# A change to a kernel

A Trainium2 kernel in raw Bass for eight cores. Each change is traced through the code before it is run; then its result is given, and at the end why.

## The inputs

From the reference program:

~~~python
kernel_name = 'mk_seq_postln_d1_jaxref_1024_4cdcf6'
def setup_inputs(seed: int = 0):
    np.random.seed(seed)
    _w = jnp.asarray
    def _L0_attn_setup():
        import jax, jax.numpy as jnp
        import numpy as np
        D_MODEL = 1024
        N_HEADS = 16
        def get_freqs(seq, n_dim):
            inv = 1.0 / 10000.0 ** (jnp.arange(0, n_dim, 2, dtype=jnp.float32) / n_dim)
            pos = jnp.arange(seq, dtype=jnp.float32)
            return pos[:, None] * inv[None, :]
        def rope(x, freq):
            xf = x.astype(jnp.float32)
            x1 = xf[..., 0::2]
            x2 = xf[..., 1::2]
            cos = jnp.cos(freq)[None, :, None, :]
            sin = jnp.sin(freq)[None, :, None, :]
            r1 = x1 * cos - x2 * sin
            r2 = x1 * sin + x2 * cos
            out = jnp.stack([r1, r2], axis=-1).reshape(x.shape)
            return out.astype(x.dtype)
        key = jax.random.key(seed)
        k1, k2, k3, k4, k5 = jax.random.split(key, 5)
        batch, seq = (2, 2048)
        x = jax.random.normal(k1, (batch, seq, D_MODEL), dtype=jnp.float16)
        scale = jnp.float16(0.02)
        qw = jax.random.normal(k2, (D_MODEL, D_MODEL), dtype=jnp.float16) * scale
        kw = jax.random.normal(k3, (D_MODEL, D_MODEL), dtype=jnp.float16) * scale
        vw = jax.random.normal(k4, (D_MODEL, D_MODEL), dtype=jnp.float16) * scale
        ow = jax.random.normal(k5, (D_MODEL, D_MODEL), dtype=jnp.float16) * scale
        return {'x': x, 'qw': qw, 'kw': kw, 'vw': vw, 'ow': ow}
    _L0_attn_in = _L0_attn_setup()
    def _L0_ffn_setup():
        import jax, jax.numpy as jnp
        import numpy as np
        H = 1024
        I = 4096
        E = 4
        LN_EPS = 1e-12
        def _layer_norm(x, gamma, beta, eps=LN_EPS):
            mu = jnp.mean(x, axis=-1, keepdims=True)
            var = jnp.mean(jnp.square(x - mu), axis=-1, keepdims=True)
            return (x - mu) * jax.lax.rsqrt(var + eps) * gamma + beta
        key = jax.random.key(seed)
        ks = jax.random.split(key, 8)
        B, S = (4, 512)
        scale = 0.02
        return {'hidden_states': jax.random.normal(ks[0], (B, S, H), jnp.float32), 'W_router': jax.random.normal(ks[1], (H, E), jnp.float32) * scale, 'W1': jax.random.normal(ks[2], (E, H, I), jnp.float32) * scale, 'b1': jax.random.normal(ks[3], (E, I), jnp.float32) * scale, 'Wo': jax.random.normal(ks[4], (I, H), jnp.float32) * scale, 'bo': jax.random.normal(ks[5], (H,), jnp.float32) * scale, 'ln_gamma': jnp.ones((H,), jnp.float32), 'ln_beta': jnp.zeros((H,), jnp.float32)}
    _L0_ffn_in = _L0_ffn_setup()
    _d = {
        "L0_attn_x": _L0_attn_in["x"],
        "L0_attn_qw": _L0_attn_in["qw"],
        "L0_attn_kw": _L0_attn_in["kw"],
        "L0_attn_vw": _L0_attn_in["vw"],
        "L0_attn_ow": _L0_attn_in["ow"],
        "L0_ffn_W_router": _L0_ffn_in["W_router"],
        "L0_ffn_W1": _L0_ffn_in["W1"],
        "L0_ffn_b1": _L0_ffn_in["b1"],
        "L0_ffn_Wo": _L0_ffn_in["Wo"],
        "L0_ffn_bo": _L0_ffn_in["bo"],
        "L0_ffn_ln_gamma": _L0_ffn_in["ln_gamma"],
        "L0_ffn_ln_beta": _L0_ffn_in["ln_beta"],
    }
    _x0 = _d["L0_attn_x"]
    _d["L0_attn_x"] = jax.random.normal(jax.random.fold_in(jax.random.key(seed), 1), (16, 2048, 1024), dtype=_x0.dtype)
    del _x0
    return _d
~~~

## The kernel

This version passes the check below. Parts that the changes do not touch are left out, as marked.

~~~python
import numpy as np
import concourse.bass as bass
import concourse.mybir as mybir
from concourse.bass_utils import run_bass_kernel_spmd
F32 = mybir.dt.float32
F16 = mybir.dt.float16
I32 = mybir.dt.int32
U8 = mybir.dt.uint8
AF = mybir.ActivationFunctionType
ALU = mybir.AluOpType
AX = mybir.AxisListType
D = 1024
S = 2048
NSEQ = 2
T = NSEQ * S
NT = T // 128
NH = 16
NCH = 8
TG = 512
# ... lines 20 to 22 left out
NE = 4
# ... lines 24 to 29 left out
NBIG = 16
NSMALL = 3
NB = NBIG + NSMALL
NST = 2 * NBIG + NSMALL
SLOTS = 128 * NST
CAP = 212832
FREE0 = 3072
E0 = FREE0 + 65536 + 24960 + 16640
E1 = E0 + 36864
class Region:
    def __init__(self, nc, base, lo, hi):
        self.nc, self.base, self.at, self.hi = nc, base, lo, hi
    def alloc(self, name, shape, dtype):
        per_part = int(np.prod(shape[1:])) * mybir.dt.size(dtype)
        h = self.nc.alloc_sbuf_tensor_at(name, list(shape), dtype, offset=self.base + self.at)
        self.at += (per_part + 31) // 32 * 32
        assert self.at <= self.hi, (name, self.at, self.hi)
        return h
def build():
    nc = bass.Bass("TRN2", target_bir_lowering=False)
    xT_d = nc.dram_tensor("xT", [D, T], F16, kind="ExternalInput").ap()
    xrows_d = nc.dram_tensor("xrows", [T, D], F16, kind="ExternalInput").ap()
    qw_d = nc.dram_tensor("qwq", [4, 128, NCH * 256], F16, kind="ExternalInput").ap()
    kw_d = nc.dram_tensor("kwq", [4, 128, NCH * 256], F16, kind="ExternalInput").ap()
    vw_d = nc.dram_tensor("vwh", [2, 128, NCH * 512], F16, kind="ExternalInput").ap()
    ow_d = nc.dram_tensor("oww", [D, D], F16, kind="ExternalInput").ap()
    wrb_d = nc.dram_tensor("wrb", [128, NE * D], F32, kind="ExternalInput").ap()
# ... lines 57 to 63 left out
    x1f_d = nc.dram_tensor("x1f", [T, D], F32, kind="Internal").ap()
    sums_d = nc.dram_tensor("sums", [2, 1024], F32, kind="Internal").ap()
    rec_d = nc.dram_tensor("recs", [2, 1024], F32, kind="Internal").ap()
    gd_d = nc.dram_tensor("gd", [NST, 128, NIC, 2, 128], F16, kind="Internal").ap()
# ... lines 68 to 78 left out
    parts = [("first", np.array([4.0, 3.0, 2.0, 1.0])), ("c256", 256.0 * np.arange(1, 17)),
# ... lines 80 to 82 left out
             ("p1", pp[:, None] + 1), ("past", pp[:, None] + 128 * np.arange(NST) + 1 + T), ("zero", np.zeros(1))]
# ... lines 84 to 92 left out
    backing = nc.alloc_sbuf_tensor("backing", [128, CAP], U8)
    base = nc.lookup_mloc(backing).addr
    RP = Region(nc, base, 0, FREE0)
    attc_s = RP.alloc("attc", [128, 640], F16)
    id16_s, id64_s, mskt_s, mskq_s, ones_s = (attc_s[:, 128 * i:128 * i + 128] for i in range(5))
    id32_s = RP.alloc("id32", [128, 128], F32)
# ... lines 99 to 101 left out
    idg_s = RP.alloc("idg", [128, NST], I32)
    ids_s = RP.alloc("ids", [128, NST], I32)
    bexp_s = RP.alloc("bexp", [128, NB], I32)
    mxc_s = [RP.alloc(f"mxc{i}", [128, 32], F32) for i in range(2)]
    negc_s = RP.alloc("negc", [128, 8], F16)
    sm_in = [RP.alloc(f"smin{i}", [128, 8], F32) for i in range(2)]
    sm_rc = [RP.alloc(f"smrc{i}", [128, 8], F32) for i in range(2)]
# ... lines 109 to 117 stand in the diff
    rt1_s = RX.alloc("rt1", [128, 2 * TG], F32)
    rt2_s = RX.alloc("rt2", [128, 2 * TG], F32)
    vst_s = [RX.alloc(f"vst{i}", [128, 512], F16) for i in range(2)]
    RX = Region(nc, base, E1, CAP)
    xts_s += [RX.alloc(f"xts{i}", [128, NCH * TG], F16) for i in range(1, NTG)]
    wqk_s += [[RX.alloc(f"w{n}1", [128, NCH * 256], F16) for n in "qk"]]
    ccs_s = RX.alloc("ccs", [128, S], F32)
    sss_s = RX.alloc("sss", [128, S], F32)
    ro_s = [RX.alloc(f"ro{n}", [128, 2 * S], F16) for n in "qk"]
    RE = Region(nc, base, E0, E1)
    e32_s = [RE.alloc(f"e32_{i}", [128, 1024], F32) for i in range(3)]
# ... lines 129 to 135 stand in the diff
    sq16a_s = RE.alloc("sq16a", [128, D], F16)
    t32_s = RE.alloc("t32", [128, TG], F32)
    athi_s = [RE.alloc(f"athi{p}", [128, TG], F16) for p in range(NP)]
    atlo_s = [RE.alloc(f"atlo{p}", [128, TG], F16) for p in range(NP)]
    ow_s = RE.alloc("ow", [128, NP * D], F16)
    xrow_s = [RE.alloc(f"xrow{i}", [128, D], F16) for i in range(2)]
    z_s = [RE.alloc(f"z{i}", [128, D], F32) for i in range(2)]
    RF = Region(nc, base, FREE0, CAP)
    X0 = RF.at
    xh_s = RF.alloc("xh", [128, NCH * SLOTS], F16)
    XL0 = RF.at
    xl_s = RF.alloc("xl", [128, NCH * SLOTS], F16)
# ... lines 148 to 151 left out
    X1 = RF.at
    w1t_s = [[RF.alloc(f"w1t{i}_{k}", [128, NE * 128], F16) for k in range(16)]
             for i in range(2)]
    stage_s = [RF.alloc(f"stage{i}", [128, 1024], F32) for i in range(2)]
    rows_s = [RF.alloc(f"rows{i}", [128, D], F32) for i in range(2)]
    G0 = RF.at
# ... lines 158 to 170 stand in the diff
    ohh_s = RR.alloc("ohh", [128, NT * NE], F16)
    tot_s = RR.alloc("tot", [128, NT * NE], F32)
    cum_s = RR.alloc("cum", [128, NT * NE], F32)
    rk_s = RR.alloc("rk", [128, NT * NE], F32)
    wk_s = RR.alloc("wk", [128, NT * NE], F32)
    sm_s = RR.alloc("sm", [128, 256], F32)
    cmp_s = RR.alloc("cmp", [128, 64], F32)
    be_s = RR.alloc("be", [128, NB * NE], F32)
    bw_s = RR.alloc("bw", [128, NB * NE], F32)
    slotf_s = RR.alloc("slotf", [128, NT], F32)
    sloti_s = RR.alloc("sloti", [128, 3 * NT], I32)
    hl_s = RR.alloc("hl", [128, 2 * NT], F32)
    ohl_s = RR.alloc("ohl", [128, NT * 128], F16)
    eq_s = RR.alloc("eq", [128, NT * NST], F32)
# ... lines 185 to 190 stand in the diff
    woh_s = RW.alloc("woh", [128, NIC * D], F16)
    wol_s = RW.alloc("wol", [128, NIC * D], F16)
    y_s = [RW.alloc(f"y{i}", [128, D], F32) for i in range(2)]
    sq16_s = RW.alloc("sq16", [128, D], F16)
    gt_s = [nc.alloc_sbuf_tensor_at(f"gt{i}", [128, NIC * 256], F16,
                                    offset=base + X1 + i * 16384) for i in range(2)]
    gam_s, bet_s = [nc.alloc_sbuf_tensor_at(n, [128, D], F32,
                                            offset=base + X1 + 32768 + i * 4096)
                    for i, n in enumerate(("gams", "bets"))]
    bo_s = nc.alloc_sbuf_tensor_at("bos", [128, D], F32, offset=base + G0)
    PA = nc.alloc_psum_tensor("PA", [128, 2048], F32)
    PB = nc.alloc_psum_tensor("PB", [128, 1024], F32)
    PC = nc.alloc_psum_tensor("PC", [128, 1024], F32)
    def sem(name):
        return nc.alloc_semaphore(name=f"sem_{name}")
    d_const = sem("d_const")
    d_xts = [sem(f"d_xts{i}") for i in range(NTG)]
    d_cs = [sem(f"d_cs{i}") for i in range(NTG)]
    d_ow, d_wv = sem("d_ow"), sem("d_wv")
    d_wqk = [sem(f"d_wqk{i}") for i in range(2)]
    d_ro = [sem(f"d_ro{i}") for i in range(2)]
    d_xrow = [sem(f"d_xrow{i}") for i in range(2)]
# ... lines 213 to 220 stand in the diff
    d_tail, d_bo = sem("d_tail"), sem("d_bo")
    d_out = [sem(f"d_out{i}") for i in range(2)]
    k_eps = sem("k_eps")
    proj_t, rope_rd, rope_v = sem("proj_t"), sem("rope_rd"), sem("rope_v")
    vproj_t, vev_s, vf_k, vone_v = sem("vproj_t"), sem("vev_s"), sem("vf_k"), sem("vone_v")
    mx_t, mx_v, negc_v, crow_t, crow_k = (sem("mx_t"), sem("mx_v"), sem("negc_v"), sem("crow_t"),
                                          sem("crow_k"))
    sc_t, exp_s, hi_s, lo_p, pv_t = (
        sem("sc_t"), sem("exp_s"), sem("hi_s"), sem("lo_p"), sem("pv_t"))
    raw_k, rc_v, mul_p, ath_p, atl_p = (sem("raw_k"), sem("rc_v"), sem("mul_p"), sem("ath_p"),
                                        sem("atl_p"))
    ow_t, z_v, ms_s, var_v, rt_s, x1_v = (sem("ow_t"), sem("z_v"), sem("ms_s"), sem("var_v"),
                                          sem("rt_s"), sem("x1_v"))
    lg_v, oh_v, rank_t, bin_v, rh_v, id_t, id_v = (
        sem("lg_v"), sem("oh_v"), sem("rank_t"), sem("bin_v"), sem("rh_v"), sem("id_t"),
        sem("id_v"))
    tr_t, trh_s, trl_v = sem("tr_t"), sem("trh_s"), sem("trl_v")
    slh_s, sll_v, ff_t, gel_s, gh_s, gl_v = (sem("slh_s"), sem("sll_v"), sem("ff_t"),
                                             sem("gel_s"), sem("gh_s"), sem("gl_v"))
    woh_k, wol_k, joint_t, y_t = sem("woh_k"), sem("wol_k"), sem("joint_t"), sem("y_t")
    xb_p, rb_p = sem("xb_p"), sem("rb_p")
    tz_v, tms_s, tvar_v, trt_s, ty_v, oms_s, ovar_v, ort_s, out_v = (
        sem("tz_v"), sem("tms_s"), sem("tvar_v"), sem("trt_s"), sem("ty_v"), sem("oms_s"),
        sem("ovar_v"), sem("ort_s"), sem("out_v"))
    from concourse.bass_core_rust import IndirectOffsetOnAxis
# ... lines 246 to 270 left out
    for g in range(NGR):
        for i in range(n_units(g)):
# ... lines 273 to 277 left out
            for a, k in WHEN[g, i]:
                if k == n_units(a) - 1:
                    LAST_AT[a] = m - 1
                    assert m + 3 <= unit0(0, a)
    assert taken == 320
    def ready(g, i, after):
        return [a for a, m in LAST_AT.items() if m == unit0(0, g) + i - after]
    def next_unit(g, i):
        return (g, i + 1) if i + 1 < n_units(g) else (g + 1, 0)
# ... lines 287 to 292 stand in the diff
    def bin_tiles(b):
        return [2 * b, 2 * b + 1] if b < NBIG else [NBIG + b]
    def bin_cols(b):
        return (256 * b, 256) if b < NBIG else (256 * NBIG + 128 * (b - NBIG), 128)
    NG = NIC * NB
    def sync_prog(E):
        for dst, srcp in ((attc_s, att_d.ap()), (id32_s, id32_d.ap())):
            E.dma_start(out=dst[:], in_=srcp).then_inc(d_const, 16)
        def xts_load(s, tg):
            c = s * S + tg * TG
            E.dma_start(out=xts_s[tg][:].rearrange("p (d t) -> p d t", d=NCH),
                        in_=xT_d[:, c:c + TG].rearrange("(d p) t -> p d t", p=128)
                        ).then_inc(d_xts[tg], 16)
        def angles(tg):
            for dst, srcp in ((ccs_s, cc_d.ap()), (sss_s, ss_d.ap())):
                E.dma_start(out=dst[:, tg * TG:(tg + 1) * TG],
                            in_=srcp[:, tg * TG:(tg + 1) * TG]).then_inc(d_cs[tg], 16)
        def wqk_load(s, qd):
            if 4 * s + qd >= 2:
                E.wait_ge(proj_t, 32 * s + 8 * (qd - 1))
            for w, src in enumerate((qw_d, kw_d)):
                E.dma_start(out=wqk_s[qd % 2][w][:], in_=src[qd]).then_inc(d_wqk[qd % 2], 16)
# ... lines 315 to 320 left out
        def x1_out(s, k):
            for t in range(s * 16 + 4 * k, s * 16 + 4 * k + 4):
                E.wait_ge(x1_v, t + 1)
                E.dma_start(out=x1f_d[t * 128:(t + 1) * 128, :],
                            in_=z_s[t % 2][:]).then_inc(d_x1st[t % 2], 16)
        def rotated_out(s, qd, w):
            n = (s * 4 + qd) * 2 + w
            E.wait_ge(rope_v, 4 * (n + 1))
            for j in range(2):
                dst = (qT_s, kT_s)[w][2 * qd + j]
# ... lines 331 to 355 left out
                        ).then_inc(d_bc, 16)
        def residual_rows(s, k, half):
            for tt in (2 * half, 2 * half + 1):
                t = s * 16 + 4 * k + tt
                if t >= 2:
# ... lines 361 to 366 stand in the diff
            else:
                for i in range(2):
                    E.wait_ge(d_x1st[i], 16 * 8 * s)
                E.wait_ge(ow_t, 16 * s)
            for tg in range(NTG):
                if tg:
# ... lines 373 to 378 stand in the diff
                    rotated_out(s, qd - 1, 1)
                    wqk_load(s, qd + 1)
# ... lines 381 to 386 stand in the diff
            E.wait_ge(vproj_t, 32 * (s + 1))
            for w in range(2):
                E.wait_ge(d_ro[w], 16 * 32 * (s + 1))
            E.dma_start(out=ow_s[:].rearrange("p (d t) -> p d t", d=NP),
                        in_=ow_d.rearrange("(d p) t -> p d t", p=128)).then_inc(d_ow, 16)
            for g in range(NGR):
# ... lines 393 to 399 left out
                elif g == NGR - 1:
                    if s + 1 < NSEQ:
# ... lines 402 to 404 left out
        for i in range(2):
            E.wait_ge(d_x1st[i], 16 * 8 * NSEQ)
        E.wait_ge(ow_t, 16 * NSEQ)
        E.wait_ge(z_v, 16 * NSEQ)
        for dst, srcp in ((wrb_s, wrb_d), (b1_s, b1_d), (kc_s, kc_d.ap()), (tri_s, tri_d.ap())):
            E.dma_start(out=dst[:], in_=srcp).then_inc(d_rc, 16)
        def w1_load(k):
            if k >= 2:
                E.wait_ge(sll_v, 2 * (k - 1))
# ... lines 414 to 424 stand in the diff
            last = (8 * q + 7) * NB + 1
            for i in range(3):
                E.wait_ge(d_gst[i], 16 * ((last - i) // 3 + 1))
            if q < 2:
                E.wait_ge(ff_t, NG if q else (NIC - 1) * NB)
# ... lines 430 to 435 left out
        def g_load(st):
            b = st // 2 if st < 2 * NBIG else st - NBIG
            last = (NIC - 1) * NB + b
# ... lines 439 to 457 left out
        for dst, srcp in ((gam_s, gam_d), (bet_s, bet_d)):
            E.dma_start(out=dst[:], in_=srcp).then_inc(d_tail, 16)
        for st in range(4, NST):
            g_load(st)
    def pool_prog(E):
        def lows(s, g, kt):
            n = unit0(s, g) + kt
            if split(n):
# ... lines 466 to 471 left out
                E.tensor_tensor(both(elo_s[a % 3])[:, :, c0:512], both(e32_s[a % 3])[:, :, c0:512],
                                both(ehi_s[a % 3])[:, :, c0:512], ALU.subtract).then_inc(lo_p, 1)
        def normalize(s, g, step):
            G, p = group(s, g), g % NP
            raw = raw_s[G % 3]
            if step == 0:
# ... lines 478 to 480 left out
                E.tensor_tensor(t32_s[0:64, :], raw[0:64, 0:512], bc_s[:, 0:512], ALU.mult)
            elif step == 1:
                E.drain()
                E.tensor_tensor(t32_s[64:128, :], raw[0:64, 512:1024], bc_s[:, 512:1024],
                                ALU.mult).then_inc(mul_p, 1)
# ... lines 486 to 490 left out
            else:
                E.wait_ge(ath_p, G + 1)
                E.tensor_tensor(atlo_s[p][:], t32_s[:], athi_s[p][:],
                                ALU.subtract).then_inc(atl_p, 1)
        for s in range(NSEQ):
            E.wait_ge(vproj_t, 32 * (s + 1))
            E.wait_ge(rope_v, 32 * (s + 1))
            for g in range(NGR):
                for kt in range(n_units(g)):
                    lows(s, g, kt)
                    if kt < 4 and g >= 3:
                        normalize(s, g - 3, kt)
                if g == NGR - 1:
                    for a in (g - 2, g - 1, g):
                        for step in range(4):
# ... lines 506 to 517 stand in the diff
            t0, n = bin_tiles(b)[0], len(bin_tiles(b))
            E.wait_ge(gl_v, G + 1)
            E.dma_start(out=gd_d[t0:t0 + n, :, ic].rearrange("t p h c -> p t (h c)"),
                        in_=gst_s[G % 3][:, 0:256 * n].rearrange("p (t x) -> p t x", t=n)
                        ).then_inc(d_gst[G % 3], 16)
# ... lines 523 to 534 stand in the diff
        E.dma_start(out=bo_s[:], in_=bo_d).then_inc(d_bo, 16)
        E.wait_ge(ff_t, NG)
        E.wait_ge(d_tail, 32)
        E.wait_ge(d_bo, 16)
        def out_scatter(st):
            E.wait_ge(out_v, st + 1)
            E.indirect_dma_start(
                out_d[:, :], IndirectOffsetOnAxis(ids_s[:, st:st + 1], 0),
                y_s[st % 2][:], None).then_inc(d_out[st % 2], 16)
        for st in range(NST):
            if st >= 2:
                E.wait_ge(ty_v, st - 1)
# ... lines 547 to 558 stand in the diff
        out_scatter(NST - 1)
        for i in range(2):
            E.wait_ge(d_out[i], 16 * ((NST - i + 1) // 2))
    def tensor_prog(E):
        E.wait_ge(d_const, 16 * 2)
        def qk_task(s, qd, w, tg):
            u = s * 32 + qd * 8 + w * 4 + tg
            ps = PA[:, (u % 2) * 1024:(u % 2) * 1024 + 1024]
            if w == 0 and tg == 0:
                E.wait_ge(d_wqk[qd % 2], 32 * (2 * s + qd // 2 + 1))
            if qd == 0 and w == 0:
                E.wait_ge(d_xts[tg], 16 * (s + 1))
            if u >= 2:
                E.wait_ge(rope_rd, u - 1)
            for dc in range(NCH):
                rhs = xts_s[tg][:, dc * TG:(dc + 1) * TG]
                for eo in range(2):
                    mm = E.matmul(ps[:, eo * 512:(eo + 1) * 512],
                                  wqk_s[qd % 2][w][:, dc * 256 + eo * 128:dc * 256 + eo * 128 + 128],
                                  rhs, start=(dc == 0), stop=(dc == NCH - 1))
            mm.then_inc(proj_t, 1)
        def v_task(s, half, tt):
            u = s * 32 + half * 16 + tt
            ps = PB[:, (u % 2) * 512:(u % 2) * 512 + 512]
# ... lines 583 to 586 left out
            for dc in range(NCH):
                c = dc * TG + tt % 4 * 128
# ... lines 589 to 610 left out
        def shift_rows(s, g):
# ... lines 612 to 615 left out
            for h in range(2):
                for j in range(4):
                    mm = E.matmul(PB[96:97, 512 * h + 128 * j:512 * h + 128 * j + 128],
# ... lines 619 to 621 left out
        def scores(s, g, kt):
# ... lines 623 to 637 left out
            for h in range(2):
                mm = E.matmul(ps[:, h * 512 + c0:h * 512 + 512], ones_s[64 * h:64 * h + 1, :],
                              crow_s[G % 3][64 * h:64 * h + 1, c0:512], start=False,
# ... lines 641 to 673 left out
        def output_part(tt, ps, pairs):
            for c in pairs:
                for lo in range(2):
                    at = (atlo_s if lo else athi_s)[c][:, tt * 128:(tt + 1) * 128]
                    for jg in range(2):
                        mm = E.matmul(ps[:, jg * 512:(jg + 1) * 512], at,
# ... lines 680 to 691 left out
        def output_rows(s):
# ... lines 693 to 703 left out
            output_part(3, PB, range(early))
            E.wait_ge(atl_p, NGR * (s + 1))
            for tt, ps in enumerate((PC[:, :], PA[:, 0:1024], PA[:, 1024:2048], PB[:, :])):
                output_part(tt, ps, range(early, NP)).then_inc(ow_t, 1)
        for s in range(NSEQ):
# ... lines 709 to 711 left out
            for qd in range(4):
                for w in range(2):
                    for tg in range(NTG):
                        qk_task(s, qd, w, tg)
                        v_task(s, qd // 2, (qd % 2) * 8 + w * 4 + tg)
# ... lines 717 to 740 left out
        E.wait_ge(z_v, 16 * NSEQ)
# ... lines 742 to 746 left out
        for t in range(NT):
            mm = E.matmul(PB[:, 0:2 * NST], ohl_s[:, t * 128:(t + 1) * 128],
                          rh_s[:, t * 2 * NST:(t + 1) * 2 * NST],
                          start=(t == 0), stop=(t == NT - 1))
        mm.then_inc(id_t, 1)
        E.wait_ge(id_v, 1)
# ... lines 753 to 764 stand in the diff
            r = E.alloc_register(name=f"bin{b}")
            E.reg_load(r, bexp_s[0:1, b:b + 1])
            held.append(r)
        bin_transposes(0)
        for ic in range(NIC):
            ip = ic % 2
            E.wait_ge(slh_s, (ic + 1) * NCH)
            E.wait_ge(sll_v, (ic + 1) * NCH)
            for b in range(NB):
                G = ic * NB + b
                c0, n = bin_cols(b)
                if ic == 0:
                    if b + 1 < NB:
                        bin_transposes(b + 1)
# ... lines 779 to 802 left out
        bank = (PA[:, 0:1024], PA[:, 1024:2048], PB[:, :], PC[:, :])
# ... lines 804 to 815 left out
        for ic in range(NIC):
            E.wait_ge(woh_k, ic + 1)
            E.wait_ge(wol_k, ic + 1)
            for st in range(4):
                if ic % 8 == 0:
                    E.wait_ge(d_gt[ic // 8 % 2][st], 16 * (ic // 16 + 1))
                at = st * 2048 + ic % 8 * 256
                mm = second(bank[st], gt_s[ic // 8 % 2][:, at:at + 256], ic)
# ... lines 824 to 827 left out
        for st in range(4, NST):
# ... lines 829 to 834 left out
    def scalar_prog(E):
# ... lines 836 to 858 left out
        def result_out(s, g):
# ... lines 860 to 863 left out
            E.activation(raw_s[G % 3][:], PB[0:65, :], AF.Copy).then_inc(raw_k, 1)
        def shift_out(s, g):
            G = group(s, g)
            E.wait_ge(crow_t, G + 1)
            for h in range(2):
                E.activation(crow_s[G % 3][64 * h:64 * h + 1, :],
                             PB[96:97, 512 * h:512 * h + 512], AF.Copy).then_inc(crow_k, 1)
# ... lines 871 to 913 left out
        def w1_high(ic):
            if ic >= 2:
                E.wait_ge(ff_t, (ic - 1) * NB)
# ... lines 917 to 922 left out
        def high_rows(b):
            for st in bin_tiles(b):
                PX = (PB, PC)[st % 2]
                E.wait_ge(tr_t, st + 1)
# ... lines 927 to 931 left out
        E.wait_ge(lg_v, NT)
        high_rows(0)
        for ic in range(NIC):
            if ic + 1 < NIC and ic:
                w1_high(ic + 1)
            for b in range(NB):
                if ic == 0 and b + 1 < NB:
                    high_rows(b + 1)
                G = ic * NB + b
# ... lines 941 to 945 left out
                if G == 0:
                    E.wait_ge(bin_v, 1)
# ... lines 948 to 960 left out
        for st in range(NST):
            y = y_s[st % 2]
            E.wait_ge(tz_v, st + 1)
            E.activation(sq16_s[:], y[:], AF.Square, accum_out=vec_s[:, 13:14])
# ... lines 965 to 971 left out
            E.activation(sq16_s[:], y[:], AF.Square, accum_out=vec_s[:, 15:16])
# ... lines 973 to 978 left out
    def route(E):
        def te(t):
            return t[:].rearrange("p (t e) -> p t e", e=NE)
        def per_e(ap):
            return ap.unsqueeze(1).broadcast_to([128, NT, NE])
        small = [sm_s[:, 4 * i:4 * i + 4] for i in range(40)]
        (n4, f4, r4, key, rank, top, fcum, fst, bpos, c4, q4, qcum, qst, u4, d4, f256, a256,
# ... lines 986 to 993 stand in the diff
                                           accum_out=lg_s[:, t * NE + e:t * NE + e + 1])
            r.then_inc(lg_v, 1)
            E.drain()
        E.tensor_reduce(mx_s[:], te(lg_s), AX.X, ALU.max)
        E.drain()
        E.tensor_tensor(te(ge_s), te(lg_s), mx_s[:].unsqueeze(2).broadcast_to([128, NT, NE]),
                        ALU.is_ge)
        E.drain()
        E.tensor_tensor(te(ge_s), te(ge_s), per_e(kc("first")), ALU.mult)
# ... lines 1003 to 1005 left out
        E.tensor_tensor(te(oh_s), te(ge_s), mx_s[:].unsqueeze(2).broadcast_to([128, NT, NE]),
                        ALU.is_equal)
# ... lines 1008 to 1012 left out
        for e in range(NE):
            E.tensor_tensor_scan(te(cum_s)[:, :, e], kc("ones"), te(tot_s)[:, :, e], kc("zero"),
                                 ALU.mult, ALU.add)
        E.drain()
        E.tensor_tensor(rk_s[:], PA[:, 0:128], cum_s[:], ALU.add)
        E.tensor_copy(n4, te(cum_s)[:, NT - 1, :])
        E.drain()
        E.tensor_tensor(rk_s[:], rk_s[:], tot_s[:], ALU.subtract)
        cmp16 = cmp_s[:].rearrange("p (e m) -> p e m", m=16)
        E.tensor_tensor(cmp16, n4.unsqueeze(2).broadcast_to([128, NE, 16]),
                        kc("c256").unsqueeze(1).broadcast_to([128, NE, 16]), ALU.is_ge)
        E.drain()
        E.tensor_reduce(f4, cmp16, AX.X, ALU.add)
        E.drain()
        E.scalar_tensor_tensor(r4, f4, -256.0, n4, ALU.mult, ALU.add)
        E.tensor_reduce(one[:, 0:1], f4, AX.X, ALU.add)
        E.tensor_tensor_scan(fcum, kc("ones")[:, 0:4], f4, kc("zero"), ALU.mult, ALU.add)
        E.drain()
        E.scalar_tensor_tensor(key, r4, 4.0, kc("key"), ALU.mult, ALU.add)
        E.tensor_scalar(one[:, 1:2], one[:, 0:1], -1.0, float(NBIG), ALU.mult, ALU.add)
        E.tensor_tensor(fst, fcum, f4, ALU.subtract)
# ... lines 1034 to 1036 left out
        E.tensor_tensor(cmp4, key.unsqueeze(1).broadcast_to([128, NE, NE]),
                        key.unsqueeze(2).broadcast_to([128, NE, NE]), ALU.is_gt)
        E.scalar_tensor_tensor(c4, r4, 129.0, c4, ALU.is_ge, ALU.add)
        E.drain()
        E.tensor_reduce(rank, cmp4, AX.X, ALU.add)
        E.drain()
        E.tensor_scalar(top, rank, one[:, 1:2], None, ALU.is_lt)
        E.tensor_scalar(bpos, rank, one[:, 0:1], None, ALU.add)
        E.drain()
        E.tensor_tensor(q4, c4, top, ALU.mult)
        E.drain()
        E.tensor_tensor(q4, c4, q4, ALU.subtract)
        E.drain()
        E.tensor_tensor_scan(qcum, kc("ones")[:, 0:4], q4, kc("zero"), ALU.mult, ALU.add)
        E.drain()
        E.tensor_tensor(qst, qcum, q4, ALU.subtract)
        E.drain()
        E.tensor_scalar(u4, qst, 128.0, 256.0 * NBIG, ALU.mult, ALU.add)
        E.drain()
        E.scalar_tensor_tensor(d4, bpos, 256.0, u4, ALU.mult, ALU.subtract)
        E.drain()
        E.tensor_tensor(d4, d4, top, ALU.mult)
        E.drain()
        E.tensor_tensor(d4, d4, u4, ALU.add)
        E.tensor_single_scalar(f256, f4, 256.0, ALU.mult)
        E.tensor_single_scalar(a256, fst, 256.0, ALU.mult)
        E.drain()
        E.scalar_tensor_tensor(delta, fcum, -256.0, d4, ALU.mult, ALU.add)
# ... lines 1065 to 1067 left out
        E.tensor_tensor(te(wk_s), te(wk_s), per_e(delta), ALU.mult)
        E.tensor_tensor(te(rk_s), te(rk_s), per_e(a256), ALU.add)
        E.drain()
        E.tensor_tensor(wk_s[:], wk_s[:], rk_s[:], ALU.add)
        E.drain()
        E.tensor_tensor(wk_s[:], wk_s[:], oh_s[:], ALU.mult)
        E.drain()
        E.tensor_reduce(slotf_s[:], te(wk_s), AX.X, ALU.add)
        E.drain()
        E.tensor_copy(sloti_s[:, 0:NT], slotf_s[:])
        E.drain()
        E.tensor_single_scalar(sloti_s[:, NT:2 * NT], sloti_s[:, 0:NT], 7, ALU.logical_shift_right)
        E.tensor_single_scalar(sloti_s[:, 2 * NT:3 * NT], sloti_s[:, 0:NT], 127, ALU.bitwise_and)
        E.drain()
        E.tensor_copy(hl_s[:], sloti_s[:, NT:3 * NT])
        E.drain()
        E.tensor_tensor(ohl_s[:].rearrange("p (t c) -> p t c", c=128),
                        kc("i128").unsqueeze(1).broadcast_to([128, NT, 128]),
                        hl_s[:, NT:2 * NT].unsqueeze(2).broadcast_to([128, NT, 128]), ALU.is_equal)
        eq3 = eq_s[:].rearrange("p (t c) -> p t c", c=NST)
        E.tensor_tensor(eq3, kc("i35").unsqueeze(1).broadcast_to([128, NT, NST]),
                        hl_s[:, 0:NT].unsqueeze(2).broadcast_to([128, NT, NST]), ALU.is_equal)
        E.drain()
        rh4 = rh_s[:].rearrange("p (t k c) -> p t k c", k=2, c=NST)
# ... lines 1092 to 1097 stand in the diff
            n = hi - lo
            num = kc("bins")[:, lo:hi].unsqueeze(2).broadcast_to([128, n, NE])
            E.tensor_tensor(got[:, lo:hi], num, first.unsqueeze(1).broadcast_to([128, n, NE]),
                            ALU.is_ge)
            E.tensor_tensor(wrk[:, lo:hi], num, last.unsqueeze(1).broadcast_to([128, n, NE]),
                            ALU.is_lt)
            E.drain()
            E.tensor_tensor(got[:, lo:hi], got[:, lo:hi], wrk[:, lo:hi], ALU.mult)
            E.drain()
        edges(0, NBIG, fst, fcum, be, bw)
        edges(NBIG, NB, qst, qcum, be, bw)
        E.tensor_tensor(bw[:, 0:NBIG], kc("bins")[:, 0:NBIG].unsqueeze(2).broadcast_to([128, NBIG, NE]),
                        bpos.unsqueeze(1).broadcast_to([128, NBIG, NE]), ALU.is_equal)
        E.drain()
        E.tensor_tensor(bw[:, 0:NBIG], bw[:, 0:NBIG],
                        top.unsqueeze(1).broadcast_to([128, NBIG, NE]), ALU.mult)
        E.drain()
        E.tensor_tensor(be[:, 0:NBIG], be[:, 0:NBIG], bw[:, 0:NBIG], ALU.add)
        E.drain()
        E.tensor_tensor(bw, be, kc("eoff").unsqueeze(1).broadcast_to([128, NB, NE]), ALU.mult)
        E.drain()
        E.tensor_reduce(slotf_s[:, 0:NB], bw, AX.X, ALU.add)
        E.drain()
        E.tensor_copy(bexp_s[:], slotf_s[:, 0:NB])
        bb = b1b_s[:].rearrange("p (b i) -> p b i", i=NIC)
        b1w = b1w_s[:].rearrange("p (b i) -> p b i", i=NIC)
        for e in range(NE):
            E.tensor_tensor(b1w if e else bb, be[:, :, e].unsqueeze(2).broadcast_to([128, NB, NIC]),
                            b1_s[:, e * NIC:(e + 1) * NIC].unsqueeze(1).broadcast_to([128, NB, NIC]),
                            ALU.mult)
            E.drain()
            if e:
# ... lines 1130 to 1149 stand in the diff
        E.wait_ge(d_const, 16 * 2)
        def rotate(s, qd, w, tg):
            u = s * 32 + qd * 8 + w * 4 + tg
            ps = both(PA[:, (u % 2) * 1024:(u % 2) * 1024 + 1024])
            cols = slice(tg * TG, (tg + 1) * TG)
            if qd == 0 and w == 0:
                E.wait_ge(d_cs[tg], 32 * (s + 1))
            E.wait_ge(proj_t, u + 1)
            E.tensor_tensor(both(rt1_s), ps, ccs_s[:, cols].unsqueeze(1).broadcast_to([128, 2, TG]),
                            ALU.mult)
            E.tensor_tensor(both(rt2_s), ps, sss_s[:, cols].unsqueeze(1).broadcast_to([128, 2, TG]),
                            ALU.mult).then_inc(rope_rd, 1)
            E.drain()
            n = (s * 4 + qd) * 2 + w
            if tg == 0 and s * 4 + qd:
                E.wait_ge(d_ro[w], 16 * 8 * (s * 4 + qd))
            E.tensor_tensor(ro_s[w][:, cols], rt1_s[:, 0:TG], rt2_s[:, TG:2 * TG], ALU.subtract)
            E.tensor_tensor(ro_s[w][:, S + tg * TG:S + (tg + 1) * TG], rt1_s[:, TG:2 * TG],
                            rt2_s[:, 0:TG], ALU.add).then_inc(rope_v, 1)
# ... lines 1169 to 1192 left out
        def residual(s, k, tt, ps):
# ... lines 1194 to 1199 left out
            E.scalar_tensor_tensor(z[:], ps, 1.0, xrow_s[t % 2][:], ALU.mult, ALU.add,
                                   accum_out=vec_s[:, 8:9]).then_inc(z_v, 1)
        def norm(s, k, tt):
            t = s * 16 + k * 4 + tt
            z = z_s[t % 2]
            E.wait_ge(ms_s, t + 1)
            E.scalar_tensor_tensor(vec_s[:, 3:4], vec_s[:, 10:11], 1.0 / D, vec_s[:, 2:3],
                                   ALU.mult, ALU.subtract).then_inc(var_v, 1)
            E.drain()
            E.wait_ge(rt_s, t + 1)
            E.reciprocal(vec_s[:, 5:6], vec_s[:, 4:5])
# ... lines 1211 to 1221 stand in the diff
            E.memset(vf_s[:, :].rearrange("p (t c) -> p t c", c=1040)[:, :, 64::65],
                     1.0)
            E.drain().then_inc(vone_v, 1)
            for w in range(2):
                E.wait_ge(d_ro[w], 16 * 32 * (s + 1))
# ... lines 1227 to 1244 left out
            for tt, ps in enumerate((PC[:, :], PA[:, 0:1024], PA[:, 1024:2048], PB[:, :])):
# ... lines 1246 to 1248 left out
        def w1_low(ic):
            if ic >= 2:
                E.wait_ge(ff_t, (ic - 1) * NB)
            for dc in range(NCH):
                E.wait_ge(slh_s, ic * NCH + dc + 1)
                E.tensor_tensor(w1t_s[ic % 2][2 * dc + 1][:],
                                stage_s[(ic * 4 + dc // 2) % 2][:, dc % 2 * 512:dc % 2 * 512 + 512],
                                w1t_s[ic % 2][2 * dc][:], ALU.subtract).then_inc(sll_v, 1)
        def low_rows(b):
            for st in bin_tiles(b):
                PX = (PB, PC)[st % 2]
                E.wait_ge(trh_s, st + 1)
                E.tensor_tensor(xl_all[:, :, st * 128:(st + 1) * 128],
                                PX[:, :].rearrange("p (d c) -> p d c", c=128),
                                xh_all[:, :, st * 128:(st + 1) * 128],
                                ALU.subtract).then_inc(trl_v, 1)
        w1_low(0)
        low_rows(0)
        for ic in range(NIC):
            if ic + 1 < NIC and ic:
                w1_low(ic + 1)
            for b in range(NB):
                if ic == 0 and b + 1 < NB:
                    low_rows(b + 1)
                G = ic * NB + b
# ... lines 1274 to 1276 left out
                E.tensor_tensor(g2[:, :, 1],
                                gf_s[G % 3][:, 0:n].rearrange("p (t c) -> p t c", c=128),
                                g2[:, :, 0], ALU.subtract).then_inc(gl_v, 1)
                if ic == 0 and b == 3:
                    w1_low(1)
        E.wait_ge(ff_t, NG)
        for k in range(NIC):
            E.wait_ge(woh_k, k + 1)
            E.tensor_tensor(wol_s[:, k * D:(k + 1) * D], stage_s[k % 2][:],
                            woh_s[:, k * D:(k + 1) * D], ALU.subtract).then_inc(wol_k, 1)
# ... lines 1287 to 1293 stand in the diff
                                   accum_out=vec_s[:, 12:13]).then_inc(tz_v, 1)
            E.wait_ge(tms_s, st + 1)
            E.scalar_tensor_tensor(vec_s[:, 3:4], vec_s[:, 13:14], 1.0 / D, vec_s[:, 2:3],
                                   ALU.mult, ALU.subtract).then_inc(tvar_v, 1)
            E.scalar_tensor_tensor(y[:], y[:], vec_s[:, 1:2], gam_s[:], ALU.subtract, ALU.mult)
# ... lines 1299 to 1303 left out
            E.scalar_tensor_tensor(y[:], y[:], vec_s[:, 5:6], r[:], ALU.mult, ALU.add,
                                   accum_out=vec_s[:, 14:15]).then_inc(ty_v, 1)
            E.wait_ge(oms_s, st + 1)
            E.scalar_tensor_tensor(vec_s[:, 3:4], vec_s[:, 15:16], 1.0 / D, vec_s[:, 2:3],
                                   ALU.mult, ALU.subtract).then_inc(ovar_v, 1)
# ... lines 1309 to 1312 left out
            E.tensor_scalar(y[:], y[:], vec_s[:, 1:2], vec_s[:, 5:6], ALU.subtract,
                            ALU.mult).then_inc(out_v, 1)
# ... lines 1315 to 1331 left out
def _stage_inputs(inputs):
# ... lines 1333 to 1345 left out
    for qd in range(4):
        for par in range(2):
            for m in range(4):
                h = 4 * qd + m
# ... lines 1350 to 1356 left out
    wrb = np.ascontiguousarray(
        np.broadcast_to(wr.T.reshape(1, NE * D), (128, NE * D))).astype(np.float32)
    w1r = np.ascontiguousarray(
        w1.reshape(NE, 4, 2, 128, NIC, 128).transpose(4, 1, 3, 2, 0, 5)
        .reshape(NIC, 4, 128, 1024)).astype(np.float32)
    b1c = np.ascontiguousarray(
        b1.reshape(NE, NIC, 128).transpose(2, 0, 1).reshape(128, NE * NIC)
# ... lines 1364 to 1386 left out
~~~

## The check

Each version is built for the chip and then run in the instruction-level simulator with its race detector on. The run must end, and the outputs must be finite and agree with the reference within bounds. A version can fail by a data race, a semaphore race, a deadlock, NaN or inf, wrong values, a read of memory that it has not written, or a refusal by the build. The simulator fills memory that was never written with NaN and refuses most reads of bytes that still belong to an earlier tile.

## Change 1, to the kernel above

~~~diff
--- before.py
+++ after.py
@@ -109,9 +109,14 @@
     RA = Region(nc, base, FREE0, E0)
     qT_s = [RA.alloc(f"qT{p}", [128, S], F16) for p in range(NP)]
     kT_s = [RA.alloc(f"kT{p}", [128, S], F16) for p in range(NP)]
+    wrl_s, lj_s, lx_s = ([nc.alloc_sbuf_tensor_at(f"{n}{i}", [128, w * D], F32,
+                                                  offset=base + FREE0 + 4096 * o)
+                          for i, o in enumerate(at)]
+                         for n, w, at in (("wrl", 2, (6, 14)), ("lj", 1, (12, 13)), ("lx", 1, (4, 5, 2, 3))))
     vp_s = RA.alloc("vp", [128, 12 * 1040], F16)
     vf_s = RA.alloc("vf", [128, 4 * 1040], F32)
     RX = Region(nc, base, E0, E1)
+    RW0 = RX
     xts_s = [RX.alloc("xts0", [128, NCH * TG], F16)]
     wqk_s = [[RX.alloc(f"w{n}0", [128, NCH * 256], F16) for n in "qk"]]
     wv_s = RX.alloc("wv", [128, NCH * 512], F16)
@@ -129,7 +134,11 @@
     ef_s = [RE.alloc(f"ef_{i}", [128, 1024], F32) for i in range(2)]
     ehi_s = [RE.alloc(f"ehi_{i}", [128, 1024], F16) for i in range(3)]
     elo_s = [RE.alloc(f"elo_{i}", [128, 1024], F16) for i in range(3)]
-    crow_s = [RE.alloc(f"crow{i}", [65, TG], F16) for i in range(3)]
+    crow_s = [RE.alloc(f"crow{i}", [65, TG], F16) for i in range(2)]
+    RE.at = max(RE.at, RW0.at)
+    lg_s = RE.alloc("lg", [128, NT * NE], F32)
+    LG0 = RE.at - 4 * NT * NE
+    crow_s += [RE.alloc("crow2", [65, TG], F16)]
     RE = Region(nc, base, E1, CAP)
     raw_s = [RE.alloc(f"raw{i}", [65, 1024], F32) for i in range(3)]
     bc_s = RE.alloc("bc", [64, 1024], F32)
@@ -158,13 +167,13 @@
     gf_s = [RF.alloc(f"gf{i}", [128, 256], F32) for i in range(3)]
     gst_s = [RF.alloc(f"gst{i}", [128, 512], F16) for i in range(3)]
     b1b_s = RF.alloc("b1b", [128, NB * NIC], F32)
+    rows_s += [RF.alloc(f"rows{i}", [128, D], F32) for i in range(2, 4)]
     RR = Region(nc, base, XL0, X1)
     wrb_s = RR.alloc("wrbs", [128, NE * D], F32)
     junk_s = [RR.alloc(f"junk{e}", [128, D], F32) for e in range(NE)]
     b1_s = RR.alloc("b1", [128, 128], F32)
     kc_s = RR.alloc("kc", [128, kc_np.shape[1]], F32)
     tri_s = RR.alloc("tri", [128, 256], F16)
-    lg_s = RR.alloc("lg", [128, NT * NE], F32)
     ge_s = RR.alloc("ge", [128, NT * NE], F32)
     mx_s = RR.alloc("mx", [128, NT], F32)
     oh_s = RR.alloc("oh", [128, NT * NE], F32)
@@ -185,6 +194,7 @@
     rh_s = RR.alloc("rh", [128, NT * 2 * NST], F16)
     idf_s = RR.alloc("idf", [128, 4 * NST], F32)
     b1w_s = RR.alloc("b1w", [128, NB * NIC], F32)
+    assert RR.at <= LG0 and LG0 + NT * NE * 4 <= X1
     RX = Region(nc, base, X0, XL0)
     xr_s = [RX.alloc(f"xr{i}", [128, D], F32) for i in range(4)]
     RW = Region(nc, base, X0, X1)
@@ -213,8 +223,10 @@
     d_su, d_sl, d_rs, d_bc = sem("d_su"), sem("d_sl"), sem("d_rs"), sem("d_bc")
     d_x1st = [sem(f"d_x1st{i}") for i in range(2)]
     d_rc = sem("d_rc")
+    d_wl = sem("d_wl")
+    d_lx = [sem(f"d_lx{i}") for i in range(4)]
     d_xr = [sem(f"d_xr{i}") for i in range(4)]
-    d_rows = [sem(f"d_rows{i}") for i in range(2)]
+    d_rows = [sem(f"d_rows{i}") for i in range(4)]
     d_slab = [sem(f"d_slab{i}") for i in range(2)]
     d_gst = [sem(f"d_gst{i}") for i in range(3)]
     d_gt = [[sem(f"d_gt{i}_{q}") for q in range(4)] for i in range(2)]
@@ -287,6 +299,7 @@
     def units():
         return [(g, i) for g in range(NGR) for i in range(n_units(g))]
     LAG = 3
+    REST = range(NT // NSEQ, NT)
     def kc(name):
         o, n = KO[name]
         return kc_s[:, o:o + n]
@@ -361,6 +374,11 @@
                     E.wait_ge(z_v, t - 1)
                 E.dma_start(out=xrow_s[t % 2][:], in_=xrows_d[t * 128:(t + 1) * 128, :]
                             ).then_inc(d_xrow[t % 2], 16)
+        def logit_rows(t):
+            if t >= 4:
+                E.wait_ge(lg_v, t - 3)
+            E.dma_start(out=lx_s[t % 4][:], in_=x1f_d[t * 128:(t + 1) * 128, :]
+                        ).then_inc(d_lx[t % 4], 16)
         for s in range(NSEQ):
             if s == 0:
                 first_loads(0)
@@ -373,6 +391,11 @@
                     xts_load(s, tg)
                 angles(tg)
             wqk_load(s, 1)
+            if s:
+                for h in range(2):
+                    E.dma_start(out=wrl_s[h][:], in_=wrb_d[:, h * 2 * D:h * 2 * D + 2 * D]).then_inc(d_wl, 16)
+                for t in range(4):
+                    logit_rows(t)
             for qd in range(4):
                 if qd in (1, 2):
                     rotated_out(s, qd - 1, 0)
@@ -381,6 +404,9 @@
                 if qd == 2:
                     E.wait_ge(vproj_t, 32 * s + 16)
                     E.dma_start(out=wv_s[:], in_=vw_d[1]).then_inc(d_wv, 16)
+                if s:
+                    for t in range(4 * qd + 4, min(4 * qd + 8, 16)):
+                        logit_rows(t)
             for qd in (2, 3):
                 rotated_out(s, qd, 0)
                 rotated_out(s, qd, 1)
@@ -414,11 +440,12 @@
             E.dma_start(out=stage_s[k % 2][:], in_=w1_d[k // 4, k % 4]).then_inc(d_slab[k % 2], 16)
         w1_load(0)
         w1_load(1)
-        for t in range(NT):
-            if t >= 4:
+        for t in REST:
+            k = t - REST[0]
+            if k >= 4:
                 E.wait_ge(lg_v, t - 3)
-            E.dma_start(out=xr_s[t % 4][:],
-                        in_=x1f_d[t * 128:(t + 1) * 128, :]).then_inc(d_xr[t % 4], 16)
+            E.dma_start(out=xr_s[k % 4][:],
+                        in_=x1f_d[t * 128:(t + 1) * 128, :]).then_inc(d_xr[k % 4], 16)
         for k in range(2, NIC * 4):
             w1_load(k)
         def g_joint(q):
@@ -506,12 +533,12 @@
                             normalize(s, a, step)
         def row_gather(st):
             E.indirect_dma_start(
-                rows_s[st % 2][:], None, x1f_d[:, :],
-                IndirectOffsetOnAxis(idg_s[:, st:st + 1], 0)).then_inc(d_rows[st % 2], 16)
+                rows_s[st % 4][:], None, x1f_d[:, :],
+                IndirectOffsetOnAxis(idg_s[:, st:st + 1], 0)).then_inc(d_rows[st % 4], 16)
         def bin_gather(b):
             for st in bin_tiles(b):
-                if st >= 2:
-                    E.wait_ge(tr_t, st - 1)
+                if st >= 4:
+                    E.wait_ge(tr_t, st - 3)
                 row_gather(st)
         def g_store(ic, b):
             G = ic * NB + b
@@ -523,12 +550,12 @@
         E.wait_ge(id_v, 1)
         for i in range(2):
             E.wait_ge(d_x1st[i], 16 * 8 * NSEQ)
-        bin_gather(0)
-        bin_gather(1)
+        for b in range(3):
+            bin_gather(b)
         for ic in range(NIC):
             for b in range(NB):
-                if ic == 0 and b + 2 < NB:
-                    bin_gather(b + 2)
+                if ic == 0 and b + 3 < NB:
+                    bin_gather(b + 3)
                 g_store(ic, b)
         for i in range(3):
             E.wait_ge(d_gst[i], 16 * ((NG - 1 - i) // 3 + 1))
@@ -547,12 +574,12 @@
             else:
                 E.wait_ge(trl_v, NST)
             row_gather(st)
-            E.wait_ge(d_rows[st % 2], 16 * ((NST - st % 2 + 1) // 2 + st // 2 + 1))
+            E.wait_ge(d_rows[st % 4], 16 * ((NST - st % 4 + 3) // 4 + st // 4 + 1))
             if st >= 2:
                 E.wait_ge(d_out[st % 2], 16 * (st // 2))
-            E.tensor_tensor(y_s[st % 2][:], rows_s[st % 2][:], bo_s[:], ALU.add).then_inc(xb_p, 1)
+            E.tensor_tensor(y_s[st % 2][:], rows_s[st % 4][:], bo_s[:], ALU.add).then_inc(xb_p, 1)
             E.wait_ge(xb_p, st + 1)
-            E.tensor_tensor(rows_s[st % 2][:], rows_s[st % 2][:], bet_s[:],
+            E.tensor_tensor(rows_s[st % 4][:], rows_s[st % 4][:], bet_s[:],
                             ALU.add).then_inc(rb_p, 1)
             if st:
                 out_scatter(st - 1)
@@ -753,12 +780,12 @@
         def bin_transposes(b):
             for st in bin_tiles(b):
                 PX = (PB, PC)[st % 2]
-                E.wait_ge(d_rows[st % 2], 16 * (st // 2 + 1))
+                E.wait_ge(d_rows[st % 4], 16 * (st // 4 + 1))
                 if st >= 2:
                     E.wait_ge(trl_v, st - 1)
                 for c in range(NCH):
                     mm = E.transpose(PX[:, c * 128:(c + 1) * 128],
-                                     rows_s[st % 2][:, c * 128:(c + 1) * 128], id32_s[:])
+                                     rows_s[st % 4][:, c * 128:(c + 1) * 128], id32_s[:])
                 mm.then_inc(tr_t, 1)
         held = []
         for b in range(NB):
@@ -986,8 +1013,8 @@
          delta) = small[:18]
         one = sm_s[:, 200:208]
         E.wait_ge(d_rc, 64)
-        for t in range(NT):
-            E.wait_ge(d_xr[t % 4], 16 * (t // 4 + 1))
+        for t in REST:
+            E.wait_ge(d_xr[t % 4], 16 * ((t - REST[0]) // 4 + 1))
             for e in range(NE):
                 r = E.scalar_tensor_tensor(junk_s[e][:], xr_s[t % 4][:], 1.0,
                                            wrb_s[:, e * D:(e + 1) * D], ALU.mult, ALU.mult,
@@ -1092,6 +1119,20 @@
         E.tensor_tensor(rh4[:, :, 0, :], eq3,
                         kc("tile").unsqueeze(2).broadcast_to([128, NT, NST]), ALU.mult)
         E.tensor_scalar(rh4[:, :, 1, :], eq3, kc("p1"), None, ALU.mult).then_inc(rh_v, 1)
+        v, w, a = idf_s[:, 0:NST], idf_s[:, NST:2 * NST], idf_s[:, 2 * NST:3 * NST]
+        E.wait_ge(id_t, 1)
+        E.tensor_copy(a, PB[:, NST:2 * NST])
+        E.drain()
+        E.scalar_tensor_tensor(v, PB[:, 0:NST], 128.0, a, ALU.mult, ALU.add)
+        E.drain()
+        E.scalar_tensor_tensor(w, v, 0.0, kc("past"), ALU.is_equal, ALU.mult)
+        E.tensor_scalar(a, v, 1.0, 0.0, ALU.subtract, ALU.max)
+        E.drain()
+        E.scalar_tensor_tensor(v, v, -1.0, w, ALU.add, ALU.add)
+        E.tensor_copy(idg_s[:], a)
+        E.drain()
+        E.tensor_copy(ids_s[:], v)
+        E.drain().then_inc(id_v, 1)
         be = be_s[:].rearrange("p (b e) -> p b e", e=NE)
         bw = bw_s[:].rearrange("p (b e) -> p b e", e=NE)
         def edges(lo, hi, first, last, got, wrk):
@@ -1130,20 +1171,6 @@
                 E.tensor_tensor(b1b_s[:], b1b_s[:], b1w_s[:], ALU.add)
                 E.drain()
         E.drain().then_inc(bin_v, 1)
-        v, w, a = idf_s[:, 0:NST], idf_s[:, NST:2 * NST], idf_s[:, 2 * NST:3 * NST]
-        E.wait_ge(id_t, 1)
-        E.tensor_copy(a, PB[:, NST:2 * NST])
-        E.drain()
-        E.scalar_tensor_tensor(v, PB[:, 0:NST], 128.0, a, ALU.mult, ALU.add)
-        E.drain()
-        E.scalar_tensor_tensor(w, v, 0.0, kc("past"), ALU.is_equal, ALU.mult)
-        E.tensor_scalar(a, v, 1.0, 0.0, ALU.subtract, ALU.max)
-        E.drain()
-        E.scalar_tensor_tensor(v, v, -1.0, w, ALU.add, ALU.add)
-        E.tensor_copy(idg_s[:], a)
-        E.drain()
-        E.tensor_copy(ids_s[:], v)
-        E.drain().then_inc(id_v, 1)
     def vector_prog(E):
         E.memset(eps5_s[:], LN_EPS_OUT)
         E.memset(eps12_s[:], LN_EPS_IN).then_inc(k_eps, 1)
@@ -1211,11 +1238,28 @@
             E.drain()
             E.tensor_scalar(z[:], z[:], vec_s[:, 1:2], vec_s[:, 5:6], ALU.subtract,
                             ALU.mult).then_inc(x1_v, 1)
+        def logit(t, e):
+            if t == 0 and e == 0:
+                E.wait_ge(d_wl, 32)
+            if e == 0:
+                E.wait_ge(d_lx[t % 4], 16 * (t // 4 + 1))
+            r = E.scalar_tensor_tensor(lj_s[e % 2][:], lx_s[t % 4][:], 1.0,
+                                       wrl_s[e // 2][:, e % 2 * D:e % 2 * D + D],
+                                       ALU.mult, ALU.mult,
+                                       accum_out=lg_s[:, t * NE + e:t * NE + e + 1])
+            if e == NE - 1:
+                r.then_inc(lg_v, 1)
+            if e % 2:
+                E.drain()
         for s in range(NSEQ):
             for qd in range(4):
                 for w in range(2):
                     for tg in range(NTG):
                         rotate(s, qd, w, tg)
+                        u = qd * 8 + w * 4 + tg
+                        if s:
+                            for e in (0, 1):
+                                logit(u // 2, u % 2 * 2 + e)
             E.wait_ge(vev_s, 32 * (s + 1))
             E.wait_ge(vf_k, 8 * (s + 1))
             E.memset(vp_s[:, :].rearrange("p (t c) -> p t c", c=1040)[:, :, 64::65], 1.0)
@@ -1287,7 +1331,7 @@
         E.wait_ge(d_tail, 32)
         bank = (PA[:, 0:1024], PA[:, 1024:2048], PB[:, :], PC[:, :])
         for st in range(NST):
-            y, r = y_s[st % 2], rows_s[st % 2]
+            y, r = y_s[st % 2], rows_s[st % 4]
             E.wait_ge(y_t, st + 1)
             E.wait_ge(xb_p, st + 1)
             E.scalar_tensor_tensor(y[:], bank[st % 4], 1.0, y[:], ALU.mult, ALU.add,
~~~

### Trace

1. The hunks, in order.
 - 109: new aliases `wrl_s` (2 x 8192 B), `lj_s` (2 x 4096 B) and `lx_s` (4 x 4096 B) at `FREE0 + 4096*o`; `RW0` names the E0..E1 region.
 - 129: `crow_s` is split and `lg_s` moves behind `max(RE.at, RW0.at)`.
 - 158, 185: two more `rows_s`, `lg` leaves RR, an assert on LG0.
 - 213, 287: `d_wl`, `d_lx[4]`, `d_rows[4]`, `REST` = tiles 16..31.
 - 361, 373, 381: SP loads `wrl_s` and the sixteen rows of sequence 0 during the projections of s=1.
 - 414, 986: the old logit loop covers only `REST`.
 - 506, 523, 547, 753, 1287: `rows_s` and `d_rows` go modulo 4, and gathers run three bins ahead.
 - 1092, 1130: the block that writes `idg_s`/`ids_s` and increments `id_v` moves ahead of the bin tables and `bin_v`.
 - 1211: `logit` runs on the Vector engine after each `rotate` of s=1.

2. Space in E0..E1 (36864 B). RX holds 8192 + 8192 + 8192 + 4096 + 4096 + 2048 = 34816. RE holds 12288 + 8192 + 6144 + 6144 + 2048 = 34816. Adding lg 512 and crow2 1024 gives 36352, which fits. LG0 = 110208 + 34816 = 145024, and no rope-phase buffer reaches it.

3. Space in RF. XL0 = 3072 + 71680 = 74752, and the end of xl is 146432. Lines 148 to 151 are left out; without an allocation there, X1 = 146432. Adding w1t 32768, stage 8192, rows 8192, gf 3072, gst 3072, b1b 2432 and new rows 8192 ends at 212352, against CAP 212832. This fits by 480 B, subject to the unseen lines. For the assert, RR without kc ends at 134848, leaving 10176 B for kc, whose printed parts are far smaller.

4. Addresses of the aliases. `qT_s[p]` is 2048 fp16 = 4096 B at slot p, and `kT_s[p]` is at slot 8+p (16 x 4096 = 65536, so NP = 8). Hence wrl0 = qT6,7; wrl1 = kT6,7; lj0, lj1 = kT4, kT5; lx0 = qT4; lx1 = qT5; lx2 = qT2; lx3 = qT3.

5. Are those bytes free when s=1 begins? SP runs `E.wait_ge(ow_t, 16 * s)`, so the PE is past sequence 0's output products, hence past its score reads. It also waits `d_x1st[i]` for 128, so rows 0..15 of `x1f_d` have landed. The s=0 rotated stores were awaited through `d_ro`. The first `logit` waits `d_wl` 32, which SP issues after those waits, so the first writes to `lj_s` are ordered too. The starting state is sound.

6. Who else writes those slots during s=1? `rotated_out(s, qd, w)` has `dst = (qT_s, kT_s)[w][2 * qd + j]` for j = 0, 1, after only `E.wait_ge(rope_v, 4 * (n + 1))` among printed lines. Lines 331 onward are left out, but the change does not alter them, so they cannot carry a guard made for the new logits. The targets are qd 0: slots 0,1,8,9; qd 1: 2,3,10,11; qd 2: 4,5,12,13; qd 3: 6,7,14,15.

7. SP's order at s=1: rows 0..3 before the loop; qd=0 loads rows 4..7; qd=1 runs `rotated_out(1,0,*)` and loads rows 8..11; qd=2 runs `rotated_out(1,1,*)` and loads rows 12..15; then come `rotated_out(1,2,*)` and `rotated_out(1,3,*)`.

8. First pass: does `rotated_out(1,0,*)` touch an alias? It writes qT0,1 and kT0,1, and no alias sits there. Closed by `(4, 5, 2, 3)` together with slots 6, 12, 13, 14.

9. Middle pass: what does `rotated_out(1,1,0)` meet? It writes qT2 and qT3 = lx2 and lx3. Just before it SP issued `logit_rows(10)` into lx2 (wait lg_v >= 7) and `logit_rows(11)` into lx3 (wait lg_v >= 8). The store waits rope_v >= 44 (n = 10), reached by the rotate of local u = 11. Row 10 is read by `logit(10, e)` at u = 20, 21. SP awaits neither `d_lx[2]` nor lg_v >= 11 before the store.

10. Might the SP queue order the row load and the rotated store? The Trainium skill's DMA page says DMAs through the same engine are not ordered; only the completion semaphore orders them. So two DMA writes to qT2 are unordered. Next, row 14 is loaded into the same qT2 over rotated Q data. No line closes this.

11. Last trips: `rotated_out(1,2,0)` writes qT4,5 = lx0, lx1 after rope_v >= 52 (u = 19). The last preceding logit wait is lg_v >= 12, for row 15. Rows 12 and 13 are read at u = 24..27, so they collide as well. `rotated_out(1,2,1)` into kT4,5 waits rope_v >= 56 while `lj_s` is still written until u = 31. `rotated_out(1,3,0)` into qT6,7 waits rope_v >= 60 (u = 27) while `wrl_s[0]` is read until u = 30.

12. Counts: lg_v rises 16 in the rope phase and 16 in `REST`, reaching NT = 32. In `REST`, t = 20 waits 17, matching its reused buffer `k % 4`. No deadlock arises there.

13. The moved block: what did `id_v` cover? Before, DVE raised `bin_v` and then `id_v`, so the PE's `E.wait_ge(id_v, 1)` implied `bexp_s` was written. Now `id_v` comes before `E.tensor_copy(bexp_s[:], ...)`. The printed PE lines from that wait go straight to `E.reg_load(r, bexp_s[0:1, b:b + 1])` with no `bin_v` wait. This is a second unordered pair, on `bexp_s`, and possibly a read of stale bytes. The PE lines 742 to 746 are left out, but they precede `id_t`, where waiting for the new, later `bin_v` could not pass.

14. Gathers: slots use `st % 4`, reuse waits tr_t >= st-3, and the PE waits 16*(st//4+1). In the tail, residue 0 has 9 earlier gathers and residue 3 has 8, matching `(NST - st % 4 + 3) // 4`. This part is consistent.

15. Weighing: the build appears to succeed, and nothing stops the run before s=1. The collision on qT2,3 is met first, during the projections, and no schedule supplies the missing order. The `bexp_s` collision comes later, and corrupted Q/K or logits would follow only as consequences. The race detector is expected to report a data race between the rotated stores and the logit rows' buffers.

Verdict before the run: it fails with a data race (chance of passing: 3 in 100).

### Result

The version failed with a data race.

~~~text
RaceCondition: Single-core race (core 0)
WRITE(qT2_60) without proper synchronization with prior op WRITE(lx2_80) that updates sem_d_lx2 to 48, but this WRITE only waited on sem_d_lx2 >= 32. Both are SDMA packets (numbered per (queue, engine) ring, over the whole run, in the order their producers registered them): prior is packets on HWDGE queue of SP (qSPDynamicHW) engines 0,1,2,3,4,5,6,7,8,9,10,11,12,13,14,15 (#296 on engine 0); current is packets on HWDGE queue of SP (qSPDynamicHW) engines 0,1,2,3,4,5,6,7,8,9,10,11,12,13,14,15 (#298 on engine 0): the two DMAs spray these bytes over their engines differently (or the simulator does  [cut]
Prior Instruction I-780 :  SP DMACopy out=[dt.float32@lx2_80_set:[[1024, 128], [1, 1024]]] in=[dt.float32@x1f_set+1310720:[[1024, 128], [1, 1024]]] queue=qSPDynamicHW mode=Copy oob_is_err=True cce_op=AluOpType.bypass single_packet=False ant_dge_precooked=True  update:S[sem_d_lx2]+=16
Current Instruction I-784 :  SP DMACopy out=[dt.float16@qT2_60_set:[[2048, 32], [1, 2048]]] in=[dt.float16@roq_99_set:[[4096, 32], [1, 2048]]] queue=qSPDynamicHW mode=Copy oob_is_err=True cce_op=AluOpType.bypass single_packet=False ant_dge_precooked=False  update:S[sem_d_ro0]+=16
~~~

## Trying a fix

Steps 9 and 10 hold for the two DMA writes: row 10's load raises `sem_d_lx2` to 48, while the `qT2` store knows only 32 (message cut later). Steps 11 and 13 need mending too. All sixteen logits must finish before `rotated_out(1,1,0)`, and the PE needs `bin_v`. Delaying that store alone deadlocks on `d_ro`.

~~~diff
--- before.py
+++ after.py
@@ -398,4 +398,8 @@
                     logit_rows(t)
             for qd in range(4):
+                if s and qd == 2:
+                    for t in range(12, 16):
+                        logit_rows(t)
+                    E.wait_ge(lg_v, 16)
                 if qd in (1, 2):
                     rotated_out(s, qd - 1, 0)
@@ -406,5 +410,5 @@
                     E.dma_start(out=wv_s[:], in_=vw_d[1]).then_inc(d_wv, 16)
                 if s:
-                    for t in range(4 * qd + 4, min(4 * qd + 8, 16)):
+                    for t in range(4 * qd + 4, min(4 * qd + 8, 12)):
                         logit_rows(t)
             for qd in (2, 3):
@@ -778,4 +782,5 @@
         mm.then_inc(id_t, 1)
         E.wait_ge(id_v, 1)
+        E.wait_ge(bin_v, 1)
         def bin_transposes(b):
             for st in bin_tiles(b):
@@ -1258,7 +1263,7 @@
                         rotate(s, qd, w, tg)
                         u = qd * 8 + w * 4 + tg
-                        if s:
-                            for e in (0, 1):
-                                logit(u // 2, u % 2 * 2 + e)
+                        if s and u < NT // NSEQ:
+                            for e in range(NE):
+                                logit(u, e)
             E.wait_ge(vev_s, 32 * (s + 1))
             E.wait_ge(vf_k, 8 * (s + 1))
~~~

Row u now finishes after rotation u, so `lg_v` reaches 16 before rotation 16 waits for the delayed store. Rows 12 to 15 are issued before that wait, with reuse waits 9 to 12, so no cycle appears. Every aliased slot is then free, and the counts and addresses stay. `bin_v` orders `bexp_s` before the register loads and depends on no later PE work. The remaining risk is a left-out wait or a further fault that the first race hid. Chance of passing: 82 in 100.

The patched version passed the check.

The run confirms that the patched version passes; it was not run on a chip. The patch cures the fault. "All sixteen logits" stands for the logits of sixteen rows, 64 in all; they must finish before that store only while `lx_s` keeps slots 2 and 3. The logits now overlap sixteen rotations, not 32. `E.wait_ge(bin_v, 1)` also holds `bin_transposes(0)`, more than `reg_load` needs; no run tested it alone. The wait and the `reg_load` loop could both stand after those transposes; the wait alone could not, since the loop comes before them.

## Why change 1 failed

The rule comes from the Trainium skill's DMA page: one queue or engine does not order two DMA writes; the completion semaphore does. The rotated stores were safe in the starting kernel although its `xr_s` starts at `X0`, the address of `qT0`: its rows were loaded only after `E.wait_ge(ow_t, 16 * NSEQ)`.

On a chip the results could be wrong (not run): row 10 could be read as Q data, and row 14, loaded after lg_v >= 11, would land on rotated Q.

The trace in hindsight. The verdict was right. Steps 9 and 10 decided it, and both hold for the two DMA writes. Step 3 rested on left-out lines 148 to 151, and said so. The second fault, step 13, was reported by neither run; the patched version has it closed, with `E.wait_ge(bin_v, 1)` before the `reg_load` of `bexp_s`. Step 11's other collisions are likewise unreported, and the patched version closes them with `E.wait_ge(lg_v, 16)`.

To carry over. When a scratch buffer is aliased onto slots that a later loop stage fills by DMA, check for each slot that the refill waits for the last write and last read of the scratch; sharing one DMA queue does not order two DMA writes.
